# A change to a kernel

A Trainium2 kernel in raw Bass. Each change is traced through the code before it is run; then its result is given, and at the end why.

## The inputs

From the reference program:

~~~python
kernel_name = 'mk_prb_d4_jaxref_r8_c8f0d7'
~~~

The reference program's inputs, by name, type and shape:

~~~text
L0_attn_hidden_states: float32 [4, 1024, 256]
L0_attn_w_qkv: float32 [768, 256]
L0_attn_b_qkv: float32 [768]
L0_ffn_Wsh_up: float32 [2, 256, 128]
L0_ffn_Wsh_down: float32 [2, 128, 256]
L0_ffn_Wrt_up: float32 [16, 256, 128]
L0_ffn_Wrt_down: float32 [16, 128, 256]
L0_ffn_W_router: float32 [256, 16]
L1_attn_wq: float32 [256, 256]
L1_attn_wk: float32 [256, 256]
L1_attn_wv: float32 [256, 256]
L1_attn_wo: float32 [256, 256]
L1_attn_lq1: float32 [32]
L1_attn_lk1: float32 [32]
L1_attn_lq2: float32 [32]
L1_attn_lk2: float32 [32]
L1_ffn_gate_cp: float32 [2033]
L1_ffn_up_cp: float32 [2033]
L1_ffn_down_cp: float32 [2033]
L2_attn_norm1_w: float32 [256]
L2_attn_norm1_b: float32 [256]
L2_attn_norm2_w: float32 [256]
L2_attn_norm2_b: float32 [256]
L2_attn_time_decay: float32 [256]
L2_attn_time_faaaa: float32 [256]
L2_attn_Wr: float32 [256, 256]
L2_attn_Wk: float32 [256, 256]
L2_attn_Wv: float32 [256, 256]
L2_attn_Wo: float32 [256, 256]
L2_attn_time_mix_r: float32 [1, 1, 256]
L2_attn_time_mix_k: float32 [1, 1, 256]
L2_attn_time_mix_v: float32 [1, 1, 256]
L2_attn_Wcr: float32 [256, 256]
L2_attn_Wck: float32 [256, 768]
L2_attn_Wcv: float32 [768, 256]
L2_attn_cm_mix: float32 [1, 1, 256]
L2_ffn_w_gate_up: float32 [2048, 256]
L2_ffn_w_proj: float32 [256, 1024]
L3_attn_w_qkv: float32 [768, 256]
L3_attn_b_qkv: float32 [768]
L3_attn_w_out: float32 [256, 256]
L3_attn_b_out: float32 [256]
L3_ffn_gate_w: float32 [8, 256]
L3_ffn_w_up: float32 [704, 256]
L3_ffn_w_gate: float32 [704, 256]
L3_ffn_w_down: float32 [256, 704]
L3_ffn_up_A: float32 [8, 16, 256]
L3_ffn_up_B: float32 [8, 704, 16]
L3_ffn_gate_A: float32 [8, 16, 256]
L3_ffn_gate_B: float32 [8, 704, 16]
L3_ffn_down_A: float32 [8, 16, 704]
L3_ffn_down_B: float32 [8, 256, 16]
~~~

## The kernel

This version passes the check below. Parts that the changes do not touch are left out, as marked.

~~~python
import concourse.bass as bass
from concourse import mybir
from contextlib import ExitStack, contextmanager
import numpy as np
F32 = mybir.dt.float32
F16 = mybir.dt.float16
BF16 = mybir.dt.bfloat16
F32R = mybir.dt.float32r
U32 = mybir.dt.uint32
ALU = mybir.AluOpType
ACT = mybir.ActivationFunctionType
AX = mybir.AxisListType
RMAX = bass.bass_isa.ReduceOp.max
RADD = bass.bass_isa.ReduceOp.add
B, S, D = 4, 1024, 256
P = 128
H = P // 2
NT = S // P
KD = D // P
CH = 512
NC = S // CH
TC = CH // P
# ... lines 23 to 38 left out
ARENA = 43360
# ... lines 40 to 49 left out
def stage(nc, *names, pool=False):
    with ExitStack() as ctx:
        sems = [ctx.enter_context(nc.semaphore(n)) for n in names]
        with nc.Block(no_gpsimd_drain=not pool) as block:
            yield (block, *sems)
        for s in sems:
            nc.sync.sem_clear(s)
        nc.all_engine_barrier(sem_only=True)
class Steps:
    def __init__(self, engine, sem):
        self.engine, self.sem, self.count = engine, sem, 0
    def __call__(self, instruction):
        self.count += 1
        instruction.then_inc(self.sem, 1)
        self.engine.wait_ge(self.sem, self.count)
# ... lines 65 to 71 left out
def begin_batch(sp, m, src, batch):
# ... lines 73 to 75 left out
    sp.dma_start(m.acc[:, :, :], tiles_of(src)[:, bass.ds(batch * NT, NT), :]).then_inc(m.acc_in, 16)
    sp.dma_start(m.x[:, :, :], tiles_of(src)[:, bass.ds(batch * NT + NT, NT), :]).then_inc(m.x_in, 16)
def forget(pool, done):
    pool.dma_reset(range(done.num, done.num + 1))
    pool.sem_clear(done)
def store_sums(sp, m, dst, batch, added):
    for t in range(0, NT, TC):
        sp.wait_ge(added, t + TC)
        sp.dma_start(tiles_of(dst)[:, bass.ds(batch * NT + t, TC), :], m.acc[:, t:t + TC, :]).then_inc(m.stored[t // TC], 16)
# ... lines 85 to 87 left out
    def take(self, *dims, dtype=F32):
        n = int(np.prod(dims))
        words = n if dtype in (F32, F32R, U32) else -(-n // 2)
        ap = self.tensor[:, self.at:self.at + words]
        self.at += words
        assert self.at <= self.tensor.shape[1], self.at
        return view(ap if dtype == ap.dtype else ap.bitcast(dtype), *dims)
def rows(dram, p=P):
    return dram.rearrange("(k p) n -> p k n", p=p)
def setup_constants(nc, m, f, io):
    with stage(nc, "cleared", "selected", "psum_cleared", "tables_in", pool=True) as \
            (block, cleared, selected, psum_cleared, tables_in):
        @block.gpsimd
        def _(pool):
            pool.memset(m.ident[:, :], 0.0).then_inc(cleared, 1)
# ... lines 103 to 120 left out
            def place(out, compare, fill, base, pattern, channel_multiplier=1):
                nonlocal n
                pool.affine_select(out=out, in_=out, compare_op=compare, fill=fill, base=base, pattern=pattern,
                                   channel_multiplier=channel_multiplier).then_inc(selected, 1)
                n += 1
                pool.wait_ge(selected, n)
# ... lines 127 to 149 left out
        def _(sp):
            sp.dma_start(m.x[:, :, :], rows(io.x[0])).then_inc(m.x_in, 16)
            for c in range(NC):
                sp.dma_start(m.sums[4 * B, c * CH:(c + 1) * CH, :], io.x[B, c * CH:(c + 1) * CH, :]).then_inc(m.stored[c], 16)
# ... lines 154 to 159 left out
def load_weights(nc, m, early, early_in, late=(), late_in=None):
    with nc.Block(no_gpsimd_drain=True) as block:
        @block.sync
        def _(sp):
            for i in range(0, len(early), 2):
                sp.dma_start(*early[i]).then_inc(early_in[i] if isinstance(early_in, list) else early_in, 16)
            for dst, src in late:
                sp.dma_start(dst, src).then_inc(late_in, 16)
        @block.scalar
        def _(act):
            for i in range(1, len(early), 2):
                act.dma_start(*early[i]).then_inc(early_in[i] if isinstance(early_in, list) else early_in, 16)
class Normalisation:
    SEMAPHORES = ("stats", "std_in", "std_done", "rstd_in", "normed", "tile_turned", "pair_stored")
    def __init__(self, m, src, dst, dst_t, sems, scale_w, scale_b, ready=None, place=0):
        self.m, self.src, self.dst, self.dst_t = m, src, dst, dst_t
        self.scale_w, self.scale_b = scale_w, scale_b
        self.ready = ready
        self.bank = 4
        self.stats, self.std_in, self.std_done, self.rstd_in, self.normed, self.turned, self.stored = sems
        self.var, self.st, self.std, self.rstd, self.veps = norm_places(m, place)
    def vector(self, dve):
        src = self.src
        for t in range(NT):
            if self.ready is not None:
                dve.wait_ge(self.ready, t + 1)
            dve.bn_stats(self.st[:, t, :], src[:, t, :]).then_inc(self.stats, 1)
# ... lines 187 to 192 left out
        dve.reciprocal(self.rstd, self.std).then_inc(self.rstd_in, 1)
# ... lines 194 to 197 left out
    def tensor(self, pe):
        for t in range(NT):
# ... lines 200 to 204 left out
            last.then_inc(self.turned, 1)
    def scalar(self, act):
        m = self.m
        act.wait_ge(self.std_in, NT + 1)
        act.activation(self.std, self.veps, ACT.Sqrt).then_inc(self.std_done, 1)
        for i in range(NT // 2):
            act.wait_ge(self.turned, 2 * (i + 1))
            cols = slice(2 * i * P, 2 * (i + 1) * P)
            pair = m.ps[:, self.bank + i, :].rearrange("p (k n) -> p k n", k=KD)
            for k in range(KD):
                last = act.activation(self.dst_t[:, k, cols], pair[:, k, :], ACT.Identity,
                                      bias=self.scale_b[:, k:k + 1], scale=self.scale_w[:, k:k + 1])
            last.then_inc(self.stored, 1)
# ... lines 218 to 221 left out
class NextNormalisation:
    SEMAPHORES = ("next_stats", "next_spread", "next_rooted", "next_scaled", "next_normed", "next_turned", "next_kept")
    def __init__(self, m, sems):
        self.m = m
        self.stats, self.spread, self.rooted, self.scaled, self.normed, self.turned, self.kept = sems
# ... lines 227 to 231 left out
    def vector_spread(self, dve):
        for t in range(NT):
            dve.wait_ge(self.stats, t + 1)
            dve.bn_aggr(self.var[:, t, :], self.st[:, t, :]).then_inc(self.spread, 1)
        dve.wait_ge(self.spread, NT)
        dve.tensor_scalar(self.veps, self.var[:, :, 1], LN_EPS, None, ALU.add).then_inc(self.spread, 1)
    def scalar_root(self, act):
        act.wait_ge(self.spread, NT + 1)
        act.activation(self.std, self.veps, ACT.Sqrt).then_inc(self.rooted, 1)
    def vector_scale(self, dve):
        dve.wait_ge(self.rooted, 1)
        dve.reciprocal(self.rstd, self.std).then_inc(self.scaled, 1)
# ... lines 244 to 248 left out
    def tensor_turn(self, pe, i, bank):
        pe.wait_ge(self.normed, 2 * (i + 1))
        if i >= 2:
            pe.wait_ge(self.kept, i - 1)
# ... lines 253 to 256 left out
        last.then_inc(self.turned, 1)
    def vector_keep(self, dve, i, bank):
        dve.wait_ge(self.turned, i + 1)
        dve.tensor_copy(self.m.xn_t[:, :, 2 * i * P:2 * (i + 1) * P],
                        self.m.ps[:, bank, :].rearrange("p (k n) -> p k n", k=KD)).then_inc(self.kept, 1)
# ... lines 262 to 264 left out
def first_normalisation(nc, m):
    with stage(nc, *NextNormalisation.SEMAPHORES) as (block, *sems):
        ahead = NextNormalisation(m, sems)
# ... lines 268 to 287 left out
def attention_operands(nc, m, a, wqkv, bias, table, rms, heads, vd, weights, src, batch, after=None, routed=None,
# ... lines 289 to 292 left out
    def sums(t):
# ... lines 294 to 302 left out
    names = ["proj", "taken", "steps", "pool_done", "rotated", "hi", "stacked", "turned", "stored", "cleared",
             "rms_in", "rms_std", "squared"]
    router = None if routed is None else PairRouting if w_router.shape[2] == E3 else Routing
    with stage(nc, *names, *(router.SEMAPHORES if routed is not None else ()), pool=True) as \
            (block, proj, taken, steps, pool_done, rotated, hi, stacked, turned, stored,
             cleared, rms_in, rms_std, squared, *route_sems):
        routing = router(m, routed, w_router, route_sems) if routed is not None else None
        @block.sync
        def _(sp):
            if after is not None:
                sp.wait_ge(*after)
            begin_batch(sp, m, src, batch)
# ... lines 315 to 317 left out
        def _(pe):
            def turn(t):
# ... lines 320 to 322 left out
                for j, stack in enumerate((a.qs, a.ks)):
# ... lines 324 to 327 left out
                last.then_inc(turned, 1)
            pe.wait_ge(*weights)
            for t in range(NT):
                if t >= 2:
                    pe.wait_ge(taken, 2 * (t - 1))
                if t == 2 and routing is not None:
                    routing.tensor_logits(pe)
                if t == 4 and routing is not None:
                    pe.wait_ge(routing.shifted, 1)
                for j, (c0, w) in enumerate(((0, 512), (512, 256))):
# ... lines 338 to 340 left out
                last.then_inc(proj, 1)
                if t >= lag:
                    turn(t - lag)
            if isinstance(routing, Routing):
                pe.wait_ge(taken, 2 * (NT - 1))
# ... lines 346 to 351 stand in the diff
                    routing.tensor_spread(pe, i)
        @block.vector
        def _(dve):
            step = Steps(dve, steps)
            def take(t):
                qk = a.qk[:, t % 3, :]
                v_out = a.v[:, t, :, 0:vd]
                dve.wait_ge(proj, t + 1)
                if t >= 3:
                    dve.wait_ge(stacked, 2 * (t - 2))
                psv = m.ps[:, 2 * (t % 2) + 1, 0:D].rearrange("p (h c) -> p h c", h=heads)
                if bias is not None:
                    dve.tensor_tensor(qk, m.ps[:, 2 * (t % 2), :], bias[:, 0:512], ALU.add).then_inc(taken, 1)
                    dve.tensor_tensor(v_out, psv, bias[:, 512:768].rearrange("p (h c) -> p h c", h=heads),
                                      ALU.add).then_inc(taken, 1)
                else:
                    dve.tensor_copy(qk, m.ps[:, 2 * (t % 2), :]).then_inc(taken, 1)
                    dve.tensor_copy(v_out, psv).then_inc(taken, 1)
            def mean_squares(t):
                ss = sums(t)
                dve.wait_ge(squared, t + 1)
                step(dve.tensor_reduce(ss, a.t1[:, t % 2, :].rearrange("p (h c) -> p h c", c=HD), AX.X, ALU.add))
                dve.tensor_scalar(ss, ss, 1.0 / HD, RMS_EPS, ALU.mult, ALU.add).then_inc(rms_in, 1)
            def rotate(t):
# ... lines 376 to 381 left out
                if rms:
                    dve.wait_ge(rms_std, t + 1)
                    step(dve.reciprocal(roots(t), roots(t)))
                    step(dve.tensor_tensor(qk3, qk3, roots(t).unsqueeze(2).broadcast_to([P, gh, HD]), ALU.mult))
# ... lines 386 to 392 left out
            for t in range(NT + lag):
# ... lines 394 to 399 left out
                if routing is not None and 2 <= t < 1 + routing.PARTS:
                    routing.vector(dve, t - 2)
            if routing is not None:
                routing.vector(dve, routing.PARTS - 1, 0)
        @block.scalar
        def _(act):
            def store(t):
                act.wait_ge(turned, t + 1)
                b0 = 4 + 2 * (t % 2)
                act.activation(a.qk_t[:, :, :, t * P:(t + 1) * P].rearrange("p n j c -> p j n c"),
                               m.ps[:, b0:b0 + 2, :].bitcast(F16).rearrange("p j (n c) -> p j n c", c=P),
                               ACT.Copy).then_inc(stored, 1)
# ... lines 412 to 416 left out
            def root(t):
                act.wait_ge(rms_in, t + 1)
                act.activation(roots(t), sums(t), ACT.Sqrt).then_inc(rms_std, 1)
            def high(t):
# ... lines 421 to 424 left out
                act.activation(slots(a.qs, t % 2)[:, :, 0:2, :],
                               qk3[:, 0:NM, :].unsqueeze(2).broadcast_to([P, NM, 2, HD]), ACT.Copy).then_inc(hi, 1)
                act.activation(slots(a.ks, t % 2)[:, :, 0:3:2, :],
                               qk3[:, NM:2 * NM, :].unsqueeze(2).broadcast_to([P, NM, 2, HD]),
                               ACT.Copy).then_inc(hi, 1)
# ... lines 430 to 435 stand in the diff
                    routing.scalar_keep(act, t - NT)
                if 0 <= t - behind < NT:
                    high(t - behind)
                if rms and t < NT:
                    root(t)
                if routing is not None and t == routing.EXP_AT:
                    routing.scalar(act)
        @block.gpsimd
        def _(pool):
            pool.memset(a.qs[:, :, :].bitcast(F32), 0.0).then_inc(cleared, 1)
            pool.memset(a.ks[:, :, :].bitcast(F32), 0.0).then_inc(cleared, 1)
            pool.wait_ge(cleared, 2)
# ... lines 448 to 453 stand in the diff
                pool.wait_ge(hi, 2 * (t + 1))
# ... lines 455 to 462 stand in the diff
        self.m, self.a, self.maps = m, a, 4
        self.pair_in, self.pair_out, self.steps, self.split_done, *self.rows_set = sems
        self.step_count = 0
        self.items, self.done = [], {}
        for g in range(NM // self.maps):
# ... lines 468 to 475 left out
            self.done[len(self.items) - 1] = g
# ... lines 477 to 489 left out
    def tensor_item(self, pe, n):
# ... lines 491 to 495 left out
        before = [i for i in range(n) if self.banks[i] == self.banks[n]]
# ... lines 497 to 506 left out
        diag = qt // TC == c
# ... lines 508 to 519 left out
    def step(self, dve, instruction):
        self.step_count += 1
        instruction.then_inc(self.steps, 1)
        dve.wait_ge(self.steps, self.step_count)
# ... lines 524 to 531 left out
    def vector_item(self, dve, n):
# ... lines 533 to 543 left out
        dve.reduce_max(a.mp[:, 2 * j:2 * j + 2, qt, c], out[:, :, 0:w], AX.X).then_inc(self.pair_out, 1)
# ... lines 545 to 566 left out
def attention(nc, m, a, maps, width, wout, out_scale, batch, store=None, routed=None):
# ... lines 568 to 592 left out
    with stage(nc, "scored", "exped", "masked", "summed", "evac", "turned", "steps", "given", "y_turned", "y_stored",
# ... lines 594 to 617 left out
        def _(pe):
            def score(v):
# ... lines 620 to 623 left out
                if v >= 2:
                    pe.wait_ge(exped, v - 1)
# ... lines 626 to 630 left out
            def values(n):
# ... lines 632 to 634 left out
                pe.wait_ge(exped, pairs * (n + 1))
# ... lines 636 to 647 left out
            def turn(t, half):
                c, j = divmod(t, TC)
                u = halves * t + half
                if j == 0:
                    pe.wait_ge(evac, groups * (c + 1))
                    if c == 0 and half == 0 and ahead is not None:
                        pe.wait_ge(ahead.kept, NT // 2)
# ... lines 655 to 662 left out
                last.then_inc(turned, 1)
# ... lines 664 to 698 left out
            pe.wait_ge(exped, n_units * pairs)
# ... lines 700 to 703 left out
        def _(act):
            for v in range(pairs * n_units):
# ... lines 706 to 713 left out
                act.activation(a.p[:, v % ring, :, q0:CH], m.ps[:, b:b + 2, q0:CH], ACT.Exp,
                               scale=HD ** -0.5).then_inc(exped, 1)
        @block.vector
        def _(dve):
# ... lines 718 to 730 left out
            def give(t, half):
# ... lines 732 to 736 left out
                sums = m.ps[:, turn_bank(u), :].rearrange("p (h c) -> p h c", c=width)
# ... lines 738 to 740 left out
                dve.wait_ge(turned, u + 1)
# ... lines 742 to 749 left out
                else:
# ... lines 751 to 755 left out
                    spread = lambda i: r2[:, :, i].unsqueeze(2).broadcast_to([P, heads // 2, vd])
# ... lines 757 to 768 left out
            def keep_sums(unit):
                dve.wait_ge(summed, last_of[unit] + 1)
                if unit >= places:
                    dve.wait_ge(turned, halves * TC)
# ... lines 773 to 777 left out
            for block in range(n_blocks + lag):
# ... lines 779 to 782 left out
                for v in range(2 * block, 2 * block + 2) if block < n_blocks else ():
                    n = v // pairs
                    q0 = first_query(n)
                    if on_diagonal(n):
                        dve.wait_ge(exped, v + 1)
                        diag = a.p[:, v % ring, :, q0:q0 + P]
                        dve.tensor_tensor(diag, diag, keep, ALU.min).then_inc(masked, 1)
# ... lines 790 to 835 left out
FFN_PARTS = 2 * KD * S + 4 * F1 // P * CH
# ... lines 837 to 839 left out
    ar = Arena(data)
    f.inter = ar.take(3, CH)
    f.gate = ar.take(2, CH)
    ar = Arena(parts)
# ... lines 844 to 846 left out
def gated_ffn(nc, m, f, wg, wu, wd, batch, store):
    ni = F1 // P
    units = NC * ni
    with stage(nc, "x_high", "x_low", "upped", "silued", "gated", "high", "low", "downed", "added",
# ... lines 851 to 896 left out
        def _(act):
            def split_x(c):
                for k in range(KD):
                    act.activation(f.x[:, 0, k, c * CH:(c + 1) * CH], m.xn_t[:, k, c * CH:(c + 1) * CH],
                                   ACT.Copy).then_inc(x_high, 1)
            def split(n):
                c, i = divmod(n, ni)
                act.wait_ge(gated, n + 1)
                act.activation(f.h[:, 0, c % 2, i, :], f.inter[:, n % 3, :], ACT.Copy).then_inc(high, 1)
# ... lines 906 to 964 left out
class Routing:
    SEMAPHORES = ("logits", "route_steps", "shifted", "exped", "chosen", "ranked")
    PARTS, EXP_AT = 5, 2
    def __init__(self, m, f, w_router, sems):
        self.m, self.f, self.w_router = m, f, w_router
        self.logits, self.steps, self.shifted, self.exped, self.chosen, self.ranked = sems
    def tensor_logits(self, pe):
# ... lines 972 to 976 left out
        last.then_inc(self.logits, 1)
# ... lines 978 to 992 left out
    def scalar(self, act):
        act.wait_ge(self.shifted, 1)
        act.activation(self.f.prob[:, :, :], self.f.prob[:, :, :], ACT.Exp).then_inc(self.exped, 1)
    def vector(self, dve, part, bank=None):
        m, f = self.m, self.f
        mx = m.small[:, 0:NT]
        spread = lambda: mx.unsqueeze(2).broadcast_to([P, NT, E_RT])
# ... lines 1000 to 1005 left out
        step = self.step
# ... lines 1007 to 1054 left out
def experts(nc, m, f, a, w_all, w_dram, weights):
    pairs = SLOT_TILES // 2
    groups = pairs // 2
    with stage(nc, "upped", "gelued", "downed", "added", "slots_in_0", "slots_in_1", "slots_in_2",
# ... lines 1059 to 1067 left out
        rest = len(mp.items) - ahead
# ... lines 1069 to 1241 left out
def spline_weights(nc, m, f, io, wg, wu, wd):
    nt = F1 // P
    ring = f.basis.shape[1]
    with stage(nc, "windows_in", "basis_in_0", "basis_in_1", "basis_in_2", "basis_in_3", "formed", "spread", "steps",
# ... lines 1246 to 1253 left out
        for n, (kind, t) in enumerate(tiles):
# ... lines 1255 to 1261 left out
        def _(sp):
# ... lines 1263 to 1267 left out
            for n, (kind, t) in enumerate(tiles):
                if n >= ring:
                    sp.wait_ge(turned, max(i for i, u in enumerate(units) if u[0] == n - ring) + 1)
                src = basis_gu[t] if kind == "gu" else basis_d[t // 4][t % 4]
                sp.dma_start(f.basis[:, n % ring, :, :], src).then_inc(basis_in[n % ring], 16)
        @block.vector
        def _(dve):
            step = Steps(dve, steps)
            dve.wait_ge(windows_in, 64)
            for i, (n, win, out) in enumerate(units):
                if i >= 4:
                    dve.wait_ge(turned, i - 3)
                if i % 2 == 1:
# ... lines 1281 to 1283 left out
                    ins.then_inc(spread, 1)
# ... lines 1285 to 1294 left out
        def _(pe):
            for i, (n, win, out) in enumerate(units):
# ... lines 1297 to 1303 left out
                else:
                    pe.wait_ge(basis_in[n % ring], 16 * (n // ring + 1))
                    pe.wait_ge(spread, i // 2 + 1)
# ... lines 1307 to 1311 left out
                last.then_inc(turned, 1)
        @block.scalar
        def _(act):
            for i, (n, win, out) in enumerate(units):
                act.wait_ge(turned, i + 1)
# ... lines 1317 to 1319 left out
                act.activation(out[0], turned_w, ACT.Copy).then_inc(stored, 1)
                act.activation(f.whole[:, i % 2, :, :], turned_w, ACT.Copy).then_inc(stored, 1)
# ... lines 1322 to 1326 left out
def lambda_scalar(nc, m, f, io):
    n = 2 * HD
    with stage(nc, "lam_in", "steps", "dots", "exped") as (block, lam_in, steps, dots, exped):
        @block.sync
        def _(sp):
            for i, src in enumerate((io.lq1, io.lk1, io.lq2, io.lk2)):
                sp.dma_start(f.lqk[:, i, :], src.partition_broadcast(P)).then_inc(lam_in, 16)
        @block.vector
        def _(dve):
# ... lines 1336 to 1339 left out
            dve.tensor_reduce(m.small[:, 0:2], f.dot[:, :, :], AX.X, ALU.add).then_inc(dots, 1)
            dve.wait_ge(exped, 1)
# ... lines 1342 to 1344 left out
        def _(act):
            act.wait_ge(dots, 1)
            act.activation(m.small[:, 2:4], m.small[:, 0:2], ACT.Exp).then_inc(exped, 1)
def ternary_weights(nc, m, f, wgu, wp, parts_in, parts_done):
    parts = f.raw.shape[1]
    ng = f.raw.shape[2] // GROUP
    with stage(nc, "steps", "ready", "turned", "stored") as (block, steps, ready, turned, stored):
        @block.vector
        def _(dve):
# ... lines 1354 to 1356 left out
            for i in range(parts):
                raw, wb, q1, q2 = f.raw[:, i, :], f.wb[:, :], f.q1[:, i, :], f.q2[:, :]
# ... lines 1359 to 1371 left out
                dve.sem_inc(ready, 1)
# ... lines 1373 to 1387 left out
        def _(pe):
            for u in range(len(outs)):
                pe.wait_ge(ready, part_of[u] + 1)
# ... lines 1391 to 1395 left out
                last.then_inc(turned, 1)
        @block.scalar
        def _(act):
            for u in range(len(outs)):
                act.wait_ge(turned, u + 1)
                act.activation(outs[u], m.ps[:, u % 4, :].bitcast(BF16)[:, 0:4 * P].rearrange("p (i n) -> p i n", n=P),
                               ACT.Copy).then_inc(stored, 1)
def time_mix_scalars(nc, m, w, weights):
    with stage(nc, "steps") as (block, steps):
# ... lines 1405 to 1409 left out
        def _(act):
            act.wait_ge(*weights)
            act.activation(w.decay[:, :], w.td[:, :], ACT.Exp).then_inc(steps, 1)
            act.wait_ge(steps, 1)
# ... lines 1414 to 1423 left out
def mixing_layer(nc, m, f, w, wg, wu, wd, batch, fetch, store):
# ... lines 1425 to 1427 left out
    with stage(nc, "mixed", "steps", "proj", "k_kept", "kv_made", "r_kept", "wkv", "outed", "summed", "rest_added",
# ... lines 1429 to 1436 left out
        second = Normalisation(m, m.xn, f.n, f.h_t[:, :, 1:S + 1], norm_sems[0:n_norm], w.n1w, w.n1b, place=1)
        third = Normalisation(m, m.xn, f.n, f.h_t[:, :, 1:S + 1], norm_sems[n_norm:2 * n_norm], w.n2w, w.n2b, ready=summed)
# ... lines 1439 to 1448 left out
        def _(sp):
# ... lines 1450 to 1453 left out
            for t, (done, count) in ((0, (mix_added, TC)), (TC, (ffn_added, NT))):
                sp.wait_ge(done, count)
# ... lines 1456 to 1587 left out
        def _(act):
            def split_x(c):
                for k in range(KD):
                    act.activation(f.x[:, 0, k, chunk(c)], m.xn_t[:, k, chunk(c)], ACT.Copy).then_inc(x_high, 1)
# ... lines 1592 to 1596 left out
            def split(n):
# ... lines 1598 to 1601 left out
                act.activation(f.h[:, 0, i, :], f.inter[:, n % 3, :], ACT.Copy).then_inc(high, 1)
# ... lines 1603 to 1611 left out
            def keep_k(u):
                act.wait_ge(proj, u + 1)
                act.activation(f.kk[:, u // 2, chunk(u % 2)], m.ps[:, 4 + u, :], ACT.Copy).then_inc(k_kept, 1)
# ... lines 1615 to 1666 left out
        def _(dve):
# ... lines 1668 to 1713 left out
            for u in range(4):
                dve.wait_ge(proj, 4 + u + 1)
                dve.wait_ge(k_kept, u + 1)
                part = f.kk[:, u // 2, chunk(u % 2)]
                dve.tensor_tensor(part, part, m.ps[:, 4 + u, :], ALU.mult).then_inc(kv_made, 1)
# ... lines 1719 to 1765 left out
        def _(pool):
# ... lines 1767 to 1772 left out
            for n in range(2 * ni):
# ... lines 1774 to 1777 left out
                pool.tensor_tensor(f.h[:, 1, i, :], f.inter[:, n % 3, :], f.h[:, 0, i, :].bitcast(F32),
                                   ALU.subtract).then_inc(low, 1)
                if i >= 1:
                    pool.wait_ge(square, n + 1)
                    if i >= 2:
# ... lines 1783 to 1795 stand in the diff
            for k in range(KD):
# ... lines 1797 to 1829 stand in the diff
        if part == 0:
            self.step = Steps(dve, self.steps)
            dve.wait_ge(self.logits, 1)
            dve.tensor_copy(f.lg[:, :, :], m.ps[:, 1, D:D + NT * E3].rearrange("p (t e) -> p t e", e=E3)
                            ).then_inc(self.shifted, 1)
            dve.wait_ge(self.shifted, 1)
            for t in range(NT):
                dve.max(f.top[:, t, :], f.lg[:, t, :]).then_inc(self.steps, 1)
            self.step.count += NT
        step = self.step
        if part == 1:
            dve.wait_ge(self.steps, step.count)
            dve.tensor_reduce(f.red[:, 0:2], f.top[:, :, 0:2].rearrange("p t r -> p r t"), AX.X,
                              ALU.max).then_inc(self.maxes, 1)
            for t in range(NT):
# ... lines 1845 to 1869 stand in the diff
            (block, low_in, low_read, low_made, firsts, seconds, silued, gated, weighted, mixed,
             lowered, masked, u_made, downed, added, biased, *max_sems):
        units = NQ * M3
        tiles = QT // P
        slots = []
# ... lines 1875 to 1882 left out
        def part(n, j):
            return m.ps[:, n % 2, j * QT:(j + 1) * QT]
        @block.tensor
        def _(pe):
# ... lines 1887 to 1892 left out
            def first(n):
# ... lines 1894 to 1900 left out
                for j, wt in enumerate((w.up, w.gate)):
                    for k in range(KD):
                        pe.matmul(part(n, j), wt[:, k, i * P:(i + 1) * P], m.xn_t[:, k, columns(q)],
                                  start=(j == 0 and k == 0), stop=False, skip_group_check=True)
                    last = pe.matmul(part(n, j), w.b[:, j, i * P:(i + 1) * P], f.m0[:, j, columns(q)],
# ... lines 1906 to 1909 left out
            def second(n):
                q, i = divmod(n, M3)
                pe.wait_ge(gated, 2 * n + 1)
                for j in range(2):
                    last = pe.matmul(part(n, j), w.b[:, j, i * P:(i + 1) * P], f.md[:, j, columns(q)],
                                     start=False, stop=True, skip_group_check=True)
                last.then_inc(seconds, 1)
            def lower(n):
# ... lines 1918 to 1926 left out
                last.then_inc(lowered, 1)
# ... lines 1928 to 1962 left out
        def _(act):
            def silu(n, r):
# ... lines 1965 to 1967 left out
                act.activation(f.s[:, r, :], part(n, 0), ACT.Silu).then_inc(silued, 1)
# ... lines 1969 to 1972 left out
        def _(dve):
            def low(c):
                cols = slice(c * CH, (c + 1) * CH)
                for j in range(2):
# ... lines 1977 to 1979 left out
                    dve.tensor_tensor(f.md[:, j, cols], f.oh[:, 1, cols], low_out, ALU.mult).then_inc(low_read, 1)
# ... lines 1981 to 1983 left out
            def gate(n, r):
                dve.wait_ge(silued, 2 * n + r + 1)
                if n >= 3:
                    dve.wait_ge(lowered, n - 2)
                    dve.wait_ge(mixed, n - 2)
                dve.tensor_tensor(f.h[:, r, n % 3, :], f.s[:, r, :], part(n, 1), ALU.mult).then_inc(gated, 1)
            def lowrank(q):
                dve.wait_ge(lowered, M3 * (q + 1))
# ... lines 1992 to 1994 left out
                dve.tensor_tensor(u, f.oh[:, 0, columns(q)], m.ps[:, 2, 0:QT], ALU.mult).then_inc(masked, 1)
# ... lines 1996 to 2044 left out
def program(nc, io, out):
    with ExitStack() as ctx:
        def sb(name, shape, dt=F32):
            return ctx.enter_context(nc.sbuf_tensor(name, shape, dt))
        m = Memory()
        m.ps = ctx.enter_context(nc.psum_tensor("ps", [P, 8, CH], F32))
# ... lines 2051 to 2054 left out
        m.sums = nc.dram_tensor("sums", (4 * B + 1, S, D), F32, kind="Internal").ap()
# ... lines 2056 to 2059 left out
        m.ident = sb("ident", [P, P])
# ... lines 2061 to 2068 left out
        m.iota_x = sb("iota_x", [P, P])
# ... lines 2070 to 2084 left out
        def place(name, words, dt=F32):
            with nc.sbuf_tensor(name, [P, words], dt) as tensor:
                yield tensor
# ... lines 2088 to 2090 left out
        with place("arena0", ARENA) as arena:
# ... lines 2092 to 2099 left out
            f.ones = ar.take(P, dtype=BF16)
            f.full_tiles = ar.take(E_RT, NT)
            f.tile_number = ar.take(SLOT_TILES, E_RT)
            f.top = ar.take(NT, 8)
# ... lines 2104 to 2109 left out
            late = [(w_all.rearrange("p (e n) -> p e n", n=EXPERT), io.w_experts0[0:E_SH].rearrange("e p n -> p e n")),
                    (m.sums[0:B, :, :], io.x[0:B, :, :]),
                    (m.slots_x.rearrange("(i p) d -> p i d", p=P), f.zeros[:, :].unsqueeze(1).broadcast_to([P, SLOT_TILES, D]))]
# ... lines 2113 to 2119 left out
            f.idxf = ar.take(NT, 8)
            f.one_hot = ar.take(2, NT, E_RT)
# ... lines 2122 to 2124 left out
            f.place = ar.take(NT, E_RT)
            f.pos = ar.take(2, NT)
            f.ended = ar.take(SLOT_TILES, E_RT)
            f.tile_of = ar.take(SLOT_TILES)
            f.tile_weights = ar.take(SLOT_TILES, dtype=U32)
            f.mid = Arena(arena, a.end).take(E_SH * NC, CH)
            ar = Arena(arena, a.free)
            f.slots = ar.take(4, 4, D)
# ... lines 2133 to 2139 stand in the diff
                attention(nc, m, a, 4, 32, None, 1.0, b, store=into[1], routed=f)
        fixed, split = 3 * KD * D + KD * D + 4 * NM * HD, 6 * KD * F1
        rest = ARENA - fixed - split
        with place("arena1", fixed) as arena, place("weight_parts1", split, F32R) as parts:
            ar = start(arena)
            wqkv = ar.take(KD, 3 * D)
            wo = ar.take(KD, D)
            turn = (ar.take(2 * NM * HD), ar.take(2 * NM * HD))
            ar = Arena(parts)
# ... lines 2149 to 2151 left out
            early = [*[(wqkv[:, :, j * D:(j + 1) * D], rows(w)) for j, w in enumerate((io.wq1, io.wk1, io.wv1))],
# ... lines 2153 to 2156 left out
            with place("making1", rest) as making:
                f = Memory()
                ar = Arena(making)
                f.win = ar.take(3, F1 // P, NSEG)
                f.basis = ar.take(4, NSEG, D)
                f.diag = ar.take(2, NSEG, P)
                f.w = ar.take(2, D)
                f.whole = ar.take(2, KD, P)
                f.lqk = ar.take(4, 2 * HD)
# ... lines 2166 to 2177 stand in the diff
        with place("arena2", fixed) as arena, place("weights2", split, F32R) as parts:
            ar = start(arena)
            w = Memory()
            w.wr, w.wk, w.wv, w.wo, w.wcr = (ar.take(KD, D) for _ in range(5))
            w.wck = ar.take(KD, F2)
# ... lines 2183 to 2186 left out
            ar = Arena(parts)
            wgu = ar.take(KD, 2 * F1, dtype=F32R)
            wp = ar.take(F1 // P, D, dtype=F32R)
            late = [(w.wr, rows(io.wr2)), (w.wk, rows(io.wk2)), (w.wv, rows(io.wv2)), (w.wo, rows(io.wo2)),
                    (w.wcr, rows(io.wcr2)), (w.wck, rows(io.wck2)), (w.wcv, rows(io.wcv2)),
                    *[(w.mix[:, j, :], v) for j, v in
                      enumerate((io.mix_r, io.mix_k, io.mix_v, io.mix_c))],
                    (w.td, io.td), (w.tf, io.tf), (w.n1w, io.n1w),
                    (w.n1b, io.n1b), (w.n2w, io.n2w), (w.n2b, io.n2b)]
            with place("making2", rest) as making:
                part = 8 * D
                f = Memory()
                ar = Arena(making)
                f.raw = ar.take(3, part)
                f.wb = ar.take(part, dtype=BF16)
                f.q1 = ar.take(3, part, dtype=BF16)
                f.q2 = ar.take(part, dtype=BF16)
                f.thr = ar.take(part // GROUP)
                f.sc = ar.take(part // GROUP, dtype=BF16)
                early = [(f.raw[:, i, h * part // 2:(h + 1) * part // 2].rearrange("p (t n) -> p t n", n=D),
# ... lines 2207 to 2213 left out
            with place("mixes2", rest - MIXING_PARTS) as data, place("ffn_parts2", MIXING_PARTS, F32R) as parts:
                f = Memory()
                ar = Arena(data)
# ... lines 2217 to 2226 left out
                f.sq = ar.take(2, CH)
                f.kk = Arena(data, n_place).take(KD, S)
                f.sg = Arena(data, n_place).take(NT, D)
                f.kc = Arena(data, st_place - 3 * KD * S).take(NC, F2 // P, CH)
                f.tmp = Arena(data, st_place).take(2, D)
# ... lines 2232 to 2238 stand in the diff
            wqkv = ar.take(KD, 3 * D)
            bqkv = ar.take(3 * D)
            wo = ar.take(KD, D)
            bo = ar.take(D)
            w = Memory()
# ... lines 2244 to 2263 left out
            ar = Arena(arena, a.scratch_end)
            f.lg = ar.take(NT, E3)
            f.top = ar.take(NT, 8)
            f.idx = ar.take(NT, 8, dtype=U32)
            f.idxf = ar.take(NT, 8)
# ... lines 2269 to 2274 stand in the diff
            f.ohx = ar.take(2, NT, P)
            f.wx = ar.take(2, NT, P)
            ar = Arena(arena, at)
            f.m0 = ar.take(2, S)
            f.md = ar.take(2, S)
            ar = Arena(arena, a.free)
            f.s = ar.take(2, QT)
            f.h = ar.take(2, 3, QT)
            f.mixed = ar.take(MIXED, QT)
# ... lines 2284 to 2290 stand in the diff
                attention(nc, m, a, 4, 32, wo, 1.0, b, store=out)
        with nc.Block() as block:
            @block.sync
            def _(sp):
                for chunk_stored in m.stored:
# ... lines 2296 to 2302 left out
def spline_grid(n_ctrl):
# ... lines 2304 to 2308 left out
    parts = [0.5 * (-f + 2 * f ** 2 - f ** 3), 0.5 * (2 - 5 * f ** 2 + 3 * f ** 3),
# ... lines 2310 to 2312 left out
    for k in range(4):
        basis[i - i[:, :1] + k, o, h] = parts[k]
# ... lines 2315 to 2380 left out
~~~

## The check

Each version is built for the chip and then run in the instruction-level simulator with its race detector on. The run must end, and the outputs must be finite and agree with the reference within bounds. A version can fail by a data race, a semaphore race, a deadlock, NaN or inf, wrong values, a read of memory that it has not written, or a refusal by the build. The simulator fills memory that was never written with NaN and refuses most reads of bytes that still belong to an earlier tile.

## Change 1, to the kernel above

~~~diff
--- before.py
+++ after.py
@@ -346,6 +346,7 @@
                 routing.tensor_ranks(pe, 0)
             if isinstance(routing, PairRouting):
                 pe.wait_ge(taken, 2 * NT)
+                routing.tensor_sums(pe)
             for i, t in enumerate(range(NT - lag, NT)):
                 turn(t)
                 if isinstance(routing, PairRouting):
@@ -430,6 +431,8 @@
             for t in range(NT + lag):
                 if rms and t < NT:
                     square(t)
+                if isinstance(routing, PairRouting) and t == NT:
+                    routing.scalar(act)
                 if t >= lag:
                     store(t - lag)
                 if isinstance(routing, PairRouting) and t >= NT:
@@ -448,6 +451,8 @@
             pool.memset(a.ks[:, :, :].rearrange("p b (h c) -> p b h c", c=64)[:, :, :, M_ROW:M_ROW + 2],
                         1.0).then_inc(cleared, 1)
             pool.memset(a.v[:, :, :, vd:vd + 1], 1.0)
+            if isinstance(routing, PairRouting):
+                routing.gpsimd(pool)
             for t in range(NT):
                 qk3 = a.qk[:, t % 3, :].rearrange("p (h c) -> p h c", c=HD)
                 qs4, ks4 = slots(a.qs, t % 2), slots(a.ks, t % 2)
@@ -455,8 +460,6 @@
                 pool.tensor_tensor(qs4[:, :, 2, :], qk3[:, 0:NM, :], qs4[:, :, 0, :], ALU.subtract).then_inc(stacked, 1)
                 pool.tensor_tensor(ks4[:, :, 1, :], qk3[:, NM:2 * NM, :], ks4[:, :, 0, :],
                                    ALU.subtract).then_inc(stacked, 1)
-                if isinstance(routing, PairRouting) and t in (3, 4):
-                    routing.pool_reduce(pool, t - 3)
 class MaximumPass:
     SEMAPHORES = ("score_pair_in", "score_pair_out", "max_steps", "max_split", "max_rows_set_0", "max_rows_set_1")
     def __init__(self, m, a, sems):
@@ -1783,13 +1786,13 @@
                         pool.wait_ge(square_summed, (ni - 1) * c + i - 1)
                     pool.tensor_tensor(f.acc[:, c, :], f.acc[:, c, :], f.sq[:, i % 2, :], ALU.add).then_inc(square_summed, 1)
 class PairRouting:
-    SEMAPHORES = ("logits", "route_steps", "shifted", "maxes", "maxes_all", "lowered_maxes", "exped", "sums", "sums_all",
-                  "spread", "spread_turned", "spread_kept")
-    PARTS, EXP_AT = 6, 4
+    SEMAPHORES = ("logits", "route_steps", "shifted", "maxes", "maxes_turned", "maxes_spread", "maxes_all", "lowered_maxes",
+                  "exped", "sums", "sums_all", "spread", "spread_turned", "spread_kept", "ones_set")
+    PARTS, EXP_AT = 3, None
     def __init__(self, m, f, w_router, sems):
         self.m, self.f, self.w_router = m, f, w_router
-        (self.logits, self.steps, self.shifted, self.maxes, self.maxes_all, self.lowered, self.exped, self.sums,
-         self.sums_all, self.spread, self.turned, self.kept) = sems
+        (self.logits, self.steps, self.shifted, self.maxes, self.maxes_turned, self.maxes_spread, self.maxes_all,
+         self.lowered, self.exped, self.sums, self.sums_all, self.spread, self.turned, self.kept, self.ones_set) = sems
     def tensor_logits(self, pe):
         m = self.m
         for t in range(NT):
@@ -1797,33 +1800,45 @@
                 last = pe.matmul(m.ps[:, 1, D + t * E3:D + (t + 1) * E3], m.xn_t[:, k, t * P:(t + 1) * P],
                                  self.w_router[:, k, :], start=(k == 0), stop=(k == KD - 1))
         last.then_inc(self.logits, 1)
-    def tensor_spread(self, pe, r):
+    def tensor_sums(self, pe):
         m, f = self.m, self.f
-        for kind, src in enumerate((f.ohx, f.wx)):
+        pe.wait_ge(self.maxes, 1)
+        pe.transpose(m.ps[0:2, 0, 0:P], f.red[:, 0:2], m.ident[:, :]).then_inc(self.maxes_turned, 1)
+        pe.wait_ge(self.ones_set, 1)
+        pe.wait_ge(self.maxes_spread, 1)
+        pe.matmul(m.ps[:, 1, 0:2], f.ones[0:2, :], f.diag[0:2, :], start=True, stop=True).then_inc(self.maxes_all, 1)
+        pe.wait_ge(self.sums, 1)
+        pe.matmul(m.ps[:, 2, 0:2], f.ones[:, :], f.red[:, 2:4], start=True, stop=True).then_inc(self.sums_all, 1)
+    def tensor_spread(self, pe, kind):
+        m, f = self.m, self.f
+        for r in range(2):
             for c in range(NC):
-                n = 4 * r + 2 * kind + c
+                n = 4 * kind + 2 * r + c
                 pe.wait_ge(self.spread, TC * (n + 1))
+                if n == 1:
+                    pe.wait_ge(self.lowered, 1)
+                if n == 2:
+                    pe.wait_ge(self.steps, 2 * NT + 3)
                 if n >= 4:
                     pe.wait_ge(self.kept, n - 3)
                 for j in range(TC):
-                    last = pe.transpose(m.ps[:, n % 4, j * P:(j + 1) * P], src[:, r, c * TC + j, :], m.ident[:, :])
+                    last = pe.transpose(m.ps[:, n % 4, j * P:(j + 1) * P], (f.ohx, f.wx)[kind][:, r, c * TC + j, :],
+                                        m.ident[:, :])
                 last.then_inc(self.turned, 1)
     def scalar(self, act):
         tw = self.f.tw[:, :, :]
         act.wait_ge(self.lowered, 1)
         act.activation(tw, tw, ACT.Exp).then_inc(self.exped, 1)
-    def scalar_keep(self, act, r):
+    def scalar_keep(self, act, kind):
         m, f = self.m, self.f
-        for kind, dst in enumerate((f.oh, f.wb)):
+        for r in range(2):
             for c in range(NC):
-                n = 4 * r + 2 * kind + c
+                n = 4 * kind + 2 * r + c
                 act.wait_ge(self.turned, n + 1)
-                act.activation(dst[:, r, c * CH:(c + 1) * CH], m.ps[:, n % 4, :], ACT.Copy).then_inc(self.kept, 1)
-    def pool_reduce(self, pool, i):
-        f = self.f
-        ready, done, op = ((self.maxes, self.maxes_all, RMAX), (self.sums, self.sums_all, RADD))[i]
-        pool.wait_ge(ready, 1)
-        pool.partition_all_reduce(f.red_all[:, 2 * i:2 * i + 2], f.red[:, 2 * i:2 * i + 2], P, op).then_inc(done, 1)
+                act.activation((f.oh, f.wb)[kind][:, r, c * CH:(c + 1) * CH], m.ps[:, n % 4, :],
+                               ACT.Copy).then_inc(self.kept, 1)
+    def gpsimd(self, pool):
+        pool.memset(self.f.ones[:, :], 1.0).then_inc(self.ones_set, 1)
     def vector(self, dve, part, bank=None):
         m, f = self.m, self.f
         tw = f.tw[:, :, :]
@@ -1845,25 +1860,29 @@
                 dve.max_index(f.idx[:, t, :], f.top[:, t, :], f.lg[:, t, :]).then_inc(self.steps, 1)
             step.count += NT
         if part == 2:
-            dve.wait_ge(self.steps, step.count)
+            dve.wait_ge(self.maxes_turned, 1)
+            step(dve.reduce_max(f.red_all[0:2, 0:1], m.ps[0:2, 0, 0:P], AX.X))
+            dve.tensor_scalar(f.diag[0:2, :], m.ident[0:2, 0:2], f.red_all[0:2, 0:1], None,
+                              ALU.mult).then_inc(self.maxes_spread, 1)
             step(dve.tensor_copy(f.idxf[:, :, :], f.idx[:, :, :]))
+            self.one_hot(dve, 0)
             dve.wait_ge(self.maxes_all, 1)
-            dve.tensor_tensor(tw, f.top[:, :, 0:2], f.red_all[:, 0:2].unsqueeze(1).broadcast_to([P, NT, 2]),
+            dve.tensor_tensor(tw, f.top[:, :, 0:2], m.ps[:, 1, 0:2].unsqueeze(1).broadcast_to([P, NT, 2]),
                               ALU.subtract).then_inc(self.lowered, 1)
-        if part == 3:
+            self.one_hot(dve, 1)
             dve.wait_ge(self.exped, 1)
             dve.tensor_reduce(f.red[:, 2:4], tw.rearrange("p t r -> p r t"), AX.X, ALU.add).then_inc(self.sums, 1)
-        if part == 4:
             dve.wait_ge(self.sums_all, 1)
-            step(dve.reciprocal(f.red[:, 0:2], f.red_all[:, 2:4]))
+            step(dve.reciprocal(f.red[:, 0:2], m.ps[:, 2, 0:2]))
             step(dve.tensor_tensor(tw, tw, f.red[:, 0:2].unsqueeze(1).broadcast_to([P, NT, 2]), ALU.mult))
-        if part == 5:
             for r in range(2):
                 for t in range(NT):
-                    dve.tensor_scalar(f.ohx[:, r, t, :], m.iota_x[:, :], f.idxf[:, t, r:r + 1], 2.0,
-                                      ALU.is_equal, ALU.mult).then_inc(self.spread, 1)
-                for t in range(NT):
                     dve.tensor_copy(f.wx[:, r, t, :], f.tw[:, t, r:r + 1].broadcast_to([P, P])).then_inc(self.spread, 1)
+    def one_hot(self, dve, r):
+        m, f = self.m, self.f
+        for t in range(NT):
+            dve.tensor_scalar(f.ohx[:, r, t, :], m.iota_x[:, :], f.idxf[:, t, r:r + 1], 2.0,
+                              ALU.is_equal, ALU.mult).then_inc(self.spread, 1)
 def lora_experts(nc, m, f, w, a, out_bias, weights):
     with stage(nc, "low_in", "low_read", "low_made", "firsts", "seconds", "silued", "gated", "weighted", "mixed",
                "lowered", "masked", "u_made", "downed", "added", "biased", *MaximumPass.SEMAPHORES, pool=True) as \
@@ -2133,7 +2152,7 @@
             f.slots_t = ar.take(2, KD, 2 * P)
             f.tile_mid = ar.take(2, 2 * P)
             first_normalisation(nc, m)
-            with nc.Fori(0, B) as b:
+            for b in range(B):
                 attention_operands(nc, m, a, wqkv, bqkv, 0, False, NM, HD, (early_in, early_done), into[0], b,
                                    (late_in, late_done), f, wroute)
                 experts(nc, m, f, a, w_all, io.w_experts0, (late_in, late_done))
@@ -2166,12 +2185,12 @@
                 f.dot = ar.take(2, 2 * HD)
                 spline_weights(nc, m, f, io, wg, wu, wd)
                 lambda_scalar(nc, m, f, io)
-            with nc.Fori(0, B) as b:
-                with place("attention1", rest) as data:
+            for b in range(B):
+                with place(f"attention1_{b}", rest) as data:
                     a = attention_memory(m, Arena(data), NM // 2, 2 * HD, NM // 2, 6)
                     attention_operands(nc, m, a, wqkv, None, turn, True, NM // 2, 2 * HD, (early_in, early_done), into[1], b)
                     attention(nc, m, a, 2, 64, wo, 1.0 - LAMBDA_INIT, b)
-                with place("ffn1", rest - FFN_PARTS) as data, place("ffn_parts1", FFN_PARTS, F32R) as parts:
+                with place(f"ffn1_{b}", rest - FFN_PARTS) as data, place(f"ffn_parts1_{b}", FFN_PARTS, F32R) as parts:
                     gated_ffn(nc, m, gated_memory(data, parts), wg, wu, wd, b, into[2])
         fixed, split = 9760 - 2 * NT * D, 3 * KD * F1
         rest = ARENA - fixed - split
@@ -2232,7 +2251,7 @@
                 ar = Arena(parts)
                 f.x = ar.take(2, KD, S, dtype=F32R)
                 f.h = ar.take(2, F1 // P, CH, dtype=F32R)
-                with nc.Fori(0, B) as b:
+                for b in range(B):
                     mixing_layer(nc, m, f, w, wgu[:, :, 0:F1], wgu[:, :, F1:2 * F1], wp, b, into[2], into[3])
         with place("arena3", ARENA) as arena:
             ar = start(arena)
@@ -2269,6 +2288,8 @@
             f.tw = ar.take(NT, 2)
             f.red = ar.take(4)
             f.red_all = ar.take(4)
+            f.diag = ar.take(2)
+            f.ones = ar.take(P)
             f.oh = ar.take(2, S)
             f.wb = ar.take(2, S)
             at = ar.at
@@ -2284,7 +2305,7 @@
             f.uu = ar.take(QT)
             f.u = ar.take(2, QT)
             assert ar.at <= a.scratch_end
-            with nc.Fori(0, B) as b:
+            for b in range(B):
                 attention_operands(nc, m, a, wqkv, bqkv, 1, False, NM, HD, (early_in, early_done), into[3], b,
                                    None, f, w.route)
                 lora_experts(nc, m, f, w, a, bo, (late_in, late_done))
~~~

### Trace

1. Hunks in order.
   - PE: `routing.tensor_sums(pe)` goes after `pe.wait_ge(taken, 2 * NT)`; it uses banks 0, 1, 2.
   - ACT: `routing.scalar(act)` moves to t == NT, before `store(t - lag)`.
   - Pool: gains `routing.gpsimd(pool)` (a memset of f.ones) and loses both `pool_reduce` calls.
   - PairRouting: three new semaphores, `PARTS, EXP_AT = 3, None`, and a new unpack order.
   - `tensor_spread` and `scalar_keep` take kind instead of r, with n = 4*kind + 2*r + c.
   - DVE: parts 2 to 5 merge into part 2, which reads PSUM directly; `one_hot` is new.
   - Program: four `nc.Fori` loops become `range(B)`, and the places inside a loop get names with b in them.
   - Layer 3 memory: `f.diag` (2 words) and `f.ones` (128 words).

2. Semaphore tuple. SEMAPHORES lists logits, route_steps, shifted, maxes, maxes_turned, maxes_spread, maxes_all, lowered_maxes, exped, sums, sums_all, spread, spread_turned, spread_kept, ones_set, which is 15. The unpack has 15 names in the same order. The stage passes `*route_sems` after 13 names. These agree.

3. When do the DVE parts run? `2 <= t < 1 + routing.PARTS` gives t = 2 and 3, hence parts 0 and 1. After the loop, `routing.vector(dve, routing.PARTS - 1, 0)` runs part 2. Every part runs once. With EXP_AT None, `t == routing.EXP_AT` is never true, so Exp is issued once, at t = 8.

4. Can ACT hang at t = 8? It waits for `lowered`, from DVE part 2, so the DVE loop must finish on what ACT gave at t <= 7. The last take(7) waits stacked 2*5 = 10, which is pool trip 4, needing hi 10 from high(4). `behind` is not printed, but turn(5) needs stacked from high(5), and ACT's store(5) at t = 7 comes before high in that trip; the old order therefore works only with behind <= 1. So high(4) is issued by t = 5. The printed rotate waits on ACT only under `if rms`, and layer 3 passes False. DVE reaches part 2.

5. Can PE reach tensor_sums? Its main loop ends with turn(5), fed by high(5) at t <= 6. taken 16 comes from take(7), which needs only proj 8 and stacked 10. Then maxes 1 comes from part 1, and ones_set from pool before its t loop. PE transposes, DVE's part 2 wakes on maxes_turned and gives maxes_spread, PE gives maxes_all, DVE gives lowered, ACT at t = 8 gives exped before store(6), DVE gives sums, PE gives sums_all. No link in this ring waits for turn(6). Placing scalar after store(6) would have closed a cycle; here it stands before.

6. After the sums: turn(6) needs high(6), issued by t = 7. ACT then does store(6), then scalar_keep(0) waiting for routing turned 1..4. PE's tensor_spread(0) has n = 0..3, none with n >= 4, so no kept wait. With behind = 1, high(7) follows scalar_keep(0), and only then turn(7) is needed. PE runs turn(7) and tensor_spread(1), where n = 4 waits kept 1 and n = 7 waits kept 4, already given. ACT at t = 9 keeps 4..7. The sequence ends.

7. Does the new spread order match what DVE increments? one_hot(0) gives 8, one_hot(1) 16, the wx copies for r = 0 give 24, for r = 1 give 32. PE's n = 0 wants 4 (ohx r 0, t 0..3), n = 3 wants 16 (ohx r 1, t 4..7), n = 4 wants 20 (wx r 0, t 0..3), n = 7 wants 32. Both sides pick source and destination by kind. Same tiles, same columns.

8. Step count. Part 0 makes a Steps and adds NT = 8; part 1 adds max_index, 8, giving 16. Part 2: reduce_max 17, idxf copy 18, reciprocal 19, multiply 20. PE's `2 * NT + 3` = 19 is the reciprocal, the reader of bank 2. The old wait for 16 before idxf is gone; does idxf read idx too early? `step` on reduce_max waits for 17, reached only once all 16 earlier increments have landed. All come from one engine, so no other increment can stand in.

9. Banks. Bank 0: last projection was t = 6, taken by 16. The transpose writes [0:2, 0:128], DVE reads after maxes_turned, and PE rewrites bank 0 at n = 0 only after maxes_spread, which follows the stepped reduce. Bank 1: matmul in [0:2], DVE's subtraction reads it and gives lowered; n = 1 waits for lowered. The logits in bank 1 were copied long before (shifted). Bank 2: held by 19 at n = 2. Bank 3: free after taken 16. Turn banks are 4 to 7. No two engines meet in a bank, which the PSUM page of the Trainium skill makes an error.

10. Operand legality. The transpose takes [128, 2] fp32 with ident to [2, 128] in PSUM. The ones matmul has K = 2, M = 128, N = 2, both fp32, both from partition 0. reduce_max over X on two partitions goes to SBUF. tensor_scalar takes a [2, 1] pointer scalar on matching partitions. The subtraction has one PSUM input, within the limit of one that the PSUM page states. Pool touches only SBUF.

11. Values. diag = ident[0:2, 0:2] times the per-row max, so ones.T @ diag puts max_n in column n on every partition: the old RMAX result. ones.T @ red[:, 2:4] gives column sums on all partitions: the old RADD. Each matmul has start=True, and nothing accumulates across groups.

12. Same-engine hazards on SBUF. diag reads red_all after a step wait. idxf is stepped before one_hot. The reciprocal overwrites red[:, 0:2]; PE's transpose read it, closed by maxes_turned. tw: DVE writes, ACT rewrites after lowered, DVE reduces after exped; the multiply follows sums_all, which needs the reduce complete. wx reads tw after step 20. one_hot(1) does not touch tw, so running it beside Exp is harmless.

13. Who writes the new buffers? f.ones by pool in each batch, waited through ones_set; f.diag whole on partitions 0 and 1 by DVE. Both lie after red_all and before oh, past scratch_end, so they share nothing with attention's scratch. ohx and wx alias m0/md, but those belong to the other stage, beyond the barrier. Is there room? 130 words shift m0 and md up; the base a.scratch_end is not printed, so the total cannot be formed.

14. Unrolled loops. batch becomes an int in `bass.ds(batch * NT + NT, NT)`. For b = 3 this asks for tiles 32..39, one batch beyond B; m.sums has 4*B + 1 batches, so the DRAM exists, but the views `into[...]` and tiles_of are left out, and whether a static slice fits them is not visible. Semaphore waits per trip are unchanged, since each Fori trip already had constant counts. Names: attention1_b, ffn1_b and ffn_parts1_b are distinct; stage names such as "steps" already repeat in passing code.

15. Weighing. No fault is found in the printed lines. The riskiest new access is the direct DVE read of `m.ps[:, 2, 0:2]` before PE refills bank 2, closed by `pe.wait_ge(self.steps, 2 * NT + 3)`; the riskiest wait is ACT's early `lowered`, closed by its place before `store(t - lag)`. What remains is the unseen arena total and the static slices, both refusals if wrong. The forecast is a pass.

Verdict before the run: it passes the check (chance of passing: 84 in 100).

### Result

The version passed the check. It also gave the right result on a Trainium2 chip.

## Why change 1 passed

A near version deadlocked:

~~~text
DeadlockException: Deadlock detected!
simulate(): machine quiescent with 33 timeline(s) still parked — deadlock:
  core 0 I-32322: parked on SemWait { wait: SyncWait { sync_type: semaphore, id: 184, ant_name: Some("sums"), wait_mode: sem_ge_imm, wait_value: Some(1), wait_reg: None }, receive_overhead_ns: 29 }
  core 0 I-32539: parked on SemWait { wait: SyncWait { sync_type: semaphore, id: 183, ant_name: Some("exped"), wait_mode: sem_ge_imm, wait_value: Some(1), wait_reg: None }, receive_overhead_ns: 7 }
[cut]
~~~

From that version to this one:

~~~diff
--- before.py
+++ after.py
@@ -432,9 +432,9 @@
                 if rms and t < NT:
                     square(t)
+                if isinstance(routing, PairRouting) and t == NT:
+                    routing.scalar(act)
                 if t >= lag:
                     store(t - lag)
                 if isinstance(routing, PairRouting) and t >= NT:
-                    if t == NT:
-                        routing.scalar(act)
                     routing.scalar_keep(act, t - NT)
                 if 0 <= t - behind < NT:
~~~

The riskiest place is the tail of the loops, at `t == NT` on ACT. On PE, `routing.tensor_sums(pe)` now stands before `turn(6)`, and it waits for `sums`. DVE gives `sums` only after `dve.wait_ge(self.exped, 1)`. ACT gives `exped` in `routing.scalar(act)`. ACT's `store(6)` waits for `turned` 7, which only `turn(6)` supplies. Exp must therefore be issued before that store. In the passing version it is: `routing.scalar(act)` at `t == NT` precedes `store(t - lag)`.

The near version put it after the store. ACT then waits for `turn(6)`, PE waits for `sums`, DVE waits for `exped`, and ACT is the one that would give it.

The message shows two of these waits by name: I-32322 parked on `sums` at 1 and I-32539 parked on `exped` at 1. These are likely PE's and DVE's. ACT's wait on `turned` falls in the cut part, so that link comes from the code. The deciding rule is that each engine has one instruction stream of its own: an engine that waits in it issues nothing behind the wait.

The value `lag` = 2 is not printed. It is inferred from `range(NT - lag, NT)` feeding a two-entry kind.

The trace in hindsight. The forecast was right. Step 5 decided it: it walked the ring and said that scalar after store(6) "would have closed a cycle", which the near version's run confirms. Recounted: 15 semaphores, steps 16, 17, 18, 19 and 20, spread counts 8, 16, 24 and 32, and 130 new words all hold. Steps 4 to 6 rest on `lag` and `behind`, whose lines are left out. Steps 13 and 14 left open the arena total and the static slices for b = 3; the pass settles both, and the chip run gave the right result.

To carry over. When a mid-stage reduction moves onto PE ahead of its remaining work, follow every wait it adds through the other engines' streams, and check that each engine issues its reply before any wait on PE's later work.
